# A change to a kernel

A Trainium2 kernel in raw Bass. Each change is traced through the code before it is run; then its result is given, and at the end why.

## The inputs

From the reference program:

~~~python
kernel_name = 'mk_flamingo_gated_d1_seqx_r4_0e168e'
~~~

The reference program's inputs, by name, type and shape:

~~~text
x: float32 [4, 1024, 256]
ctx_1024: float32 [4, 77, 256]
mask_BxS2_if1: int32 [4, 77]
g_xattn: float32 [1]
g_ffn: float32 [1]
L0_xattn_Wq: float32 [256, 256]
L0_xattn_Wk: float32 [256, 256]
L0_xattn_Wv: float32 [256, 256]
L0_xattn_Wo: float32 [256, 256]
L0_ffn_Wr: float32 [48, 256]
L0_ffn_W1: float32 [48, 4, 256, 256]
L0_ffn_b1: float32 [48, 4, 256]
L0_ffn_W2: float32 [48, 4, 256, 64]
L0_ffn_b2: float32 [48, 4, 64]
~~~

## The kernel

This version passes the check below. Parts that the changes do not touch are left out, as marked.

~~~python
from contextlib import ExitStack
import concourse.bass as bass
from concourse import mybir
F32 = mybir.dt.float32
BF16 = mybir.dt.bfloat16
I32 = mybir.dt.int32
U32 = mybir.dt.uint32
ALU = mybir.AluOpType
ACT = mybir.ActivationFunctionType
AX = mybir.AxisListType
one = bass.ds
P = 128
B, N, D = 4, 1024, 256
NK = 77
H, DK = 16, 16
DV = DK + 1
E, S, M, KO = 48, 4, 256, 64
KC = D // P
TOK = B * N
NT = TOK // P
CAP = int(1.5 * TOK / E)
EPS = 1e-5
HH = H // KC
FLAT = HH * NK
BANKS = ((0, 4), (4, 10), (10, 16))
CH = 124
NCH = -(-FLAT // CH)
HALF = N // 2
G2 = 64
LP = G2 + E
LT = 4
GT = LT // 2
NG = NT // LT
NL = 2 * NG
GB = NG // B
SORT = CAP.bit_length() - 1
ROUNDS = CAP // 8
RS = ROUNDS // LT
STEPS = NG * LT
W = 8
LOOPS = E // W
NM = S * 2
MASKED = 1e30
TAKEN = -3e38
GROUPS = ((0, 4), (4, 8), (8, 10))
PIECES = (((0, 4),), ((4, 8), (8, 10)), ((10, 16),))
FEW, MANY = 4, 6
PARTS = FEW + 1
TLAG, SLAG, DLAG, OLAG, GLAG = 1, 2, 3, 4, 5
FIRST_PAIR, LAST_PAIR = 4, NT // 2
SETS = NT // 8
PICK = GLAG + LT
META = 6
AHEAD = 3
ORDERING = [(level, stage, part) for level in range(3) for stage in range(SORT + 1)
            for part in range(2 if stage or level == 1 else 1)]
V_CTX = 1 + KC
V_BIAS = V_CTX + 2
V_VALUES = V_BIAS + 2 + HH + B
V_BLOCKS = V_VALUES + NCH
V_PARAMS = V_BLOCKS + 2
C_IDENT, C_SHIFTED, C_HEADS, C_ALL = 2, 4, 7, 14
C_MERGE = C_ALL + 16
A_GATE = 1
A_KEYS = A_GATE + HH
MERGE_LIM, MERGE_SUM, MERGE_PLACE = 21, 39, 58
def chunk(i):
    a = CH * i
    n = min(CH, FLAT - a)
    return a, n, a // NK, (a + n - 1) // NK - a // NK + 1
def there(k, lag):
    return not isinstance(k, int) or 0 <= k - lag < NT
def past(t, back):
    return not isinstance(t, int) or t >= back
def stat_tiles(k):
    return [k] + [8 + (SETS - 1) * k + i for i in range(SETS - 1)] if k < 8 else []
def apart(eng, s, value):
    value = value if isinstance(value, int) else eng.to_reg(value)
    eng.wait_ge(s["ready"], 1)
    return value
def compare(dve, a, b, n, w, part):
    av, bv = (t[:, 0:n * CAP].rearrange("p (m t w) -> p m t w", t=2, w=w) for t in (a, b))
    return dve.tensor_tensor(bv[:, :, part, :], av[:, :, 0, :], av[:, :, 1, :], (ALU.max, ALU.min)[part])
def build(nc, x, ctx_in, mask, g_xattn, g_ffn, Wq, Wk, Wv, Wo, Wr, W1, b1, W2, b2, out):
    normed = nc.dram_tensor("normed", [TOK, D], F32, kind="Internal").ap()
    table = nc.dram_tensor("table", [E * NL * CAP, 2], F32, kind="Internal").ap()
    out_rows = out.rearrange("b n d -> (b n) d")
    with ExitStack() as ctx:
        def sb(name, shape, dt=F32):
            return ctx.enter_context(nc.sbuf_tensor(name, shape, dt))
        score_ps = ctx.enter_context(nc.psum_tensor("score_ps", [P, 4, 512], F32))
        bank = [ctx.enter_context(nc.psum_tensor(f"bank{i}", [P, 512], F32)) for i in range(4)]
# ... lines 93 to 97 left out
        s = {n: ctx.enter_context(nc.semaphore(n)) for n in names}
        x_in = [ctx.enter_context(nc.semaphore(f"x_in{i}")) for i in range(2 * B)]
        x2_stored = [ctx.enter_context(nc.semaphore(f"x2_stored{i}")) for i in range(2)]
        w_in = [ctx.enter_context(nc.semaphore(f"w_in{i}")) for i in range(W)]
        meta_in = [ctx.enter_context(nc.semaphore(f"meta_in{i}")) for i in range(W)]
        xg_in = [ctx.enter_context(nc.semaphore(f"xg_in{i}")) for i in range(4)]
# ... lines 104 to 123 left out
        probT = sb("probT", [P, 2, KC * NCH, P])
# ... lines 125 to 131 left out
        after = B * D + KC * B * NK
# ... lines 133 to 139 left out
        x2 = sb("x2", [P, 2, D])
        x2T = sb("x2T", [P, 2, KC, P])
        ln1 = [sb(f"ln1_{n}", [P, *w]) for n, w in (("st", (SETS, 6)), ("mv", (NT, 2)), ("var", (NT, 1)),
                                                    ("rstd", (NT, 2)))]
        ln2 = [sb(f"ln2_{n}", [P, 2, w]) for n, w in (("st", 6), ("mv", 2), ("var", 1), ("rstd", 2))]
        logit = sb("logit", [LP, GB * GT * P])
        work = sb("work", [LP, GT * P])
        m8 = sb("m8", [LP, 2, RS, 8])
        i8 = sb("i8", [LP, 2, RS, 8], U32)
        lval = sb("lval", [LP, NG, CAP])
        lidx = sb("lidx", [LP, NG, CAP], BF16)
        logit_by_group = logit[:].rearrange("p (h c) -> p h c", h=GB)
        lval_by_step, lidx_by_step = (a[:].rearrange("p g (s w) -> p (g s) w", s=LT) for a in (lval, lidx))
        w1 = [sb(f"w1_{i}", [P, S, KC, M]) for i in range(W)]
        w2 = [sb(f"w2_{i}", [P, S, 2, KO]) for i in range(W)]
        b2r = [sb(f"b2r_{i}", [P, D]) for i in range(W)]
        slot_of = sb("slot_of", [P, E], U32)
        pick = sb("pick", [P, W], U32)
        meta = sb("meta", [P, W, 2])
        hT = probT[:, :, 0:NM, :]
        xg = [xn[:, 0, :], xn[:, 1, :]] + [qT[:, a].rearrange("p c t -> p (c t)") for a in range(2)]
        xgT, yb, yo = xT, o_sb, x2
        listbase_i = sb("listbase_i", [LP, NG], I32)
        listbase = sb("listbase", [LP, NG])
        slot_i = lval[:, 0, :].bitcast(I32)
        base_i = lval[:, 1, :].bitcast(I32)
        slot_f = sb("slot_f", [LP, CAP])
        base_f = sb("base_f", [LP, CAP])
        both = sb("both", [LP, E])
        lim = sb("lim", [LP, 2])
        wz = sb("wz", [LP, 2])
        counts = sb("counts", [LP, 2, NG])
        cuts = sb("cuts", [LP, 2, NG])
        cnt = sb("cnt", [E, 2, NL])
        cut = sb("cut", [E, 2, NL])
        run = sb("run", [E, 4, NG + NL])
        small = sb("small", [E, 3, NL])
        need, avail, eq = small[:, 0, 0:1], small[:, 1, :], small[:, 2, :]
        free = kblk[0:LP].rearrange("p a f -> p (a f)")
        at = [0]
        def take(n):
            at[0] += n
            return free[:, at[0] - n:at[0]]
        above, at_least, vexp = (take(NG * CAP).rearrange("p (l c) -> p l c", l=NG) for _ in range(3))
        ahead_a, ahead_b = take(3 * CAP), take(3 * CAP)
        sort_a, sort_b = take(CAP), take(CAP)
        lower, expo, place = take(CAP)[0:E], take(CAP)[0:E], take(CAP)
        best = sort_a[0:E]
        ids_f = probT[0:LP].rearrange("p a q t -> p (a q t)")[:, 0:NG * CAP].rearrange("p (l c) -> p l c", l=NG)
        tab = prob[0:LP].rearrange("p a f -> p (a f)")[:, 0:NG * CAP * 2].rearrange("p (l c w) -> p l c w", l=NG, w=2)
        xpairs = xall[:].rearrange("p (n u) d -> p n u d", u=2)
        xt_ps, q_psum = bank[2][:, 0:D], bank[2][:, D:2 * D]
        ot_ps, y_psum = bank[3][:, 0:D], bank[3][:, D:2 * D]
        pv_psum, lg_psum = score_ps[:, 3, 0:H * DV], score_ps[:, 0, 512 - P:]
        h_psum = [score_ps[:, 2 * v:2 * v + 2, :].rearrange("p a (m t) -> p (a m) t", t=P) for v in range(2)]
        def block_ps(i):
            _, n, _, nh = chunk(i)
            to = score_ps[0:n, i, :] if i < 4 else bank[3][0:n, :]
            return to[:, 0:KC * B * DV * nh].rearrange("p (c b w) -> p c b w", c=KC, b=B)
        block = ctx.enter_context(nc.Block())
        @block.sync
        def _(sp):
            def load_x(b, u):
                sp.dma_start(xpairs[:, 4 * b:4 * b + 4, u, :],
                             x[b, u * HALF:(u + 1) * HALF, :].rearrange("(j p) d -> p j d", p=P)
                             ).then_inc(x_in[2 * b + u], 16)
            def load_weights(e, i):
                sp.dma_start(w1[i][:], W1[one(e, 1)][0].rearrange("s (p c) m -> p s c m", c=KC)).then_inc(w_in[i], 16)
                sp.dma_start(w2[i][:], W2[one(e, 1)][0].rearrange("s (p c) k -> p s c k", c=2)).then_inc(w_in[i], 16)
                sp.dma_start(b2r[i][:], b2[one(e, 1)].rearrange("a s k -> a (s k)").broadcast_to([P, D])
                             ).then_inc(w_in[i], 16)
            def store_normed(b, j, u):
                sp.wait_ge(s["x2_ready"], 8 * b + 2 * j + u + 1)
                sp.dma_start(normed[one((8 * b + j + 4 * u) * P, P)], x2[:, u, :]).then_inc(x2_stored[u], 16)
            for dst, src, sem in ((wk, Wk, "wk_in"), (None, None, "ctx_in"), (wv, Wv, "wv_in"), (wq, Wq, "wts_in"),
                                  (wo, Wo, "wts_in")):
# ... lines 216 to 224 left out
            with sp.Fori(0, B) as b:
# ... lines 226 to 228 left out
                for u in range(2):
                    sp.dma_start(out[one(b, 1)][0][u * HALF:(u + 1) * HALF].rearrange("(j p) d -> p j d", p=P),
                                 xpairs[:, one(4 * b, 4), u, :]).then_inc(s["out_stored"], 16)
            with sp.Fori(1, LOOPS) as it:
                for i in range(W):
# ... lines 234 to 238 left out
        def _(pool):
            made = [0]
            def make(ins):
                made[0] += 1
                ins.then_inc(s["consts"], 1)
                pool.wait_ge(s["consts"], made[0])
            def affine(t, compare, fill, base, pattern, channel):
                make(pool.affine_select(out=t, in_=t, compare_op=compare, fill=fill, base=base, pattern=pattern,
                                        channel_multiplier=channel))
# ... lines 248 to 256 left out
            for i, (n, by) in enumerate((("filed", 4), ("taken", 1), ("loaded", 2), ("ready", 1))):
                pool.memset(filler[:, i:i + 1], 0.0).then_inc(s[n], by)
            make(pool.tensor_copy(ident16[:], ident[:]))
            pool.wait_ge(s["v_prep"], V_BIAS)
            for b in range(B):
                make(pool.affine_select(out=bias_tab[:, 2 * b, :], in_=row_bias[:, b, :], compare_op=ALU.is_ge,
                                        fill=MASKED, base=0, pattern=[[-1, NK]], channel_multiplier=1))
            assert made[0] == C_ALL
            make(pool.iota(listbase_i[:], pattern=[[N, B], [GT * P, GB]], base=0, channel_multiplier=0))
            make(pool.iota(listbase_i[G2:LP], pattern=[[N, B], [GT * P, GB]], base=HALF, channel_multiplier=0))
            make(pool.iota(slot_i, pattern=[[1, CAP]], base=0, channel_multiplier=0))
            make(pool.memset(base_f[:], 0.0))
            make(pool.iota(base_i, pattern=[[1, CAP]], base=0, channel_multiplier=NL * CAP))
            make(pool.tensor_copy(listbase[:], listbase_i[:]))
            make(pool.tensor_copy(slot_f[:], slot_i))
            make(pool.tensor_copy(base_f[0:E], base_i[0:E]))
            for t in (both, lim, wz, counts, cuts, run):
                make(pool.memset(t[:], 0.0))
            make(pool.tensor_copy(both[0:E], ident[0:E, 0:E]))
            make(pool.tensor_copy(both[G2:LP], ident[0:E, 0:E]))
            assert made[0] == C_MERGE
            def rstd(n, i, ln, ready, mid, done):
                _, mv, var, to = ln
                pool.wait_ge(s[ready], apart(pool, s, n + 1))
                pool.tensor_scalar(var[:, i, :], mv[:, i, 1:2], EPS, None, ALU.add).then_inc(s[mid], 1)
                pool.wait_ge(s[mid], 2 * n + 1)
                pool.tensor_tensor(to[:, i, 0:1], var[:, i, :], minus_half[:], ALU.pow).then_inc(s[mid], 1)
                pool.wait_ge(s[mid], apart(pool, s, 2 * n + 2))
                pool.tensor_scalar(to[:, i, 1:2], mv[:, i, 0:1], to[:, i, 0:1], -1.0, ALU.mult, ALU.mult
                                   ).then_inc(s[done], 1)
            def file(q, v):
                pool.wait_ge(s["places"], RS * q + RS)
                pool.tensor_copy(lval_by_step[:, one(q, 1), :], m8[:, v:v + 1].rearrange("p a r w -> p a (r w)")
                                 ).then_inc(s["filed"], 1)
                pool.tensor_copy(lidx_by_step[:, one(q, 1), :], i8[:, v:v + 1].rearrange("p a r w -> p a (r w)")
                                 ).then_inc(s["filed"], 1)
            def step(k, u):
                tiles = stat_tiles(k) if isinstance(k, int) else []
                for i, t in enumerate(tiles[0:1]):
                    rstd(SETS * k + i, t, ln1, "aggr1", "var1", "rstd1")
                if past(k, PICK + 1):
                    file(k - PICK - 1, (u + PICK + 1) % 2)
                if there(k, OLAG):
                    rstd(k - OLAG, (u + OLAG) % 2, ln2, "aggr2", "var2", "rstd2")
                for i, t in enumerate(tiles[1:], 1):
                    rstd(SETS * k + i, t, ln1, "aggr1", "var1", "rstd1")
            for k in range(PICK + 1):
                step(k, k % 2)
            with pool.Fori((PICK + 1) // 2, LAST_PAIR) as n:
                for u in range(2):
                    step(2 * n + u, u)
            for k in range(NT, NT + GLAG):
                step(k, k % 2)
            q = NT + GLAG - PICK - 1
            file(q, q % 2)
            assert q + 1 == STEPS - LT
            for q in range(STEPS - LT, STEPS):
                file(q, q % 2)
            pool.wait_ge(s["filed"], 2 * STEPS + 4)
            pool.tensor_tensor(ids_f, lidx[:], listbase[:].rearrange("p (l a) -> p l a", a=1)
                               .broadcast_to([LP, NG, CAP]), ALU.add).then_inc(s["ids_done"], 1)
            pool.wait_ge(s["ids_done"], 1)
            pool.tensor_copy(tab[:, :, :, 0].bitcast(U32), ids_f).then_inc(s["ids_done"], 1)
            def gather_meta(e, i):
                pool.tensor_copy(pick[:, i:i + 1], slot_of[:, one(e, 1)]).then_inc(s["picked"], 1)
                pool.wait_ge(s["picked"], apart(pool, s, e + 1))
                pool.indirect_dma_start(meta[:, i, :], None, table,
                                        bass.IndirectOffsetOnAxis(ap=pick[:, i:i + 1], axis=0)
                                        ).then_inc(meta_in[i], 16)
            def gather_tokens(e, uses, i):
                pool.wait_ge(meta_in[i], apart(pool, s, 16 * uses + 16))
                if past(e, 4):
                    pool.wait_ge(s["xg_ps"], apart(pool, s, e - 3))
                pool.indirect_dma_start(xg[i % 4], None, normed,
                                        bass.IndirectOffsetOnAxis(ap=meta[:, i, 0:1].bitcast(U32), axis=0)
                                        ).then_inc(xg_in[i % 4], 16)
            def scatter(e, i):
                pool.wait_ge(s["yo_ready"], apart(pool, s, e + 1))
                if past(e, 1):
                    pool.wait_ge(s["scattered"], apart(pool, s, 16 * e))
                pool.indirect_dma_start(out_rows, bass.IndirectOffsetOnAxis(ap=meta[:, i, 0:1].bitcast(U32), axis=0),
                                        yo[:, i % 2, :], None, compute_op=ALU.add).then_inc(s["scattered"], 16)
            def expert(it, i, last):
                e = W * it + i
                if not last or i + AHEAD < W:
                    gather_tokens(e + AHEAD, it + (i + AHEAD) // W, (i + AHEAD) % W)
                scatter(e, i)
                if not last or i + META < W:
                    gather_meta(e + META, (i + META) % W)
            pool.wait_ge(s["slots_ready"], 1)
            pool.wait_ge(s["table_stored"], 32)
            for u in range(2):
                pool.wait_ge(x2_stored[u], 16 * NT // 2)
            pool.wait_ge(s["out_stored"], 16 * 2 * B)
            for e in range(AHEAD):
# ... lines 352 to 365 left out
        def _(dve):
            prep = [0]
            def link(ins, more=False):
                prep[0] += 1
                ins.then_inc(s["v_prep"], 1)
                if not more:
                    dve.wait_ge(s["v_prep"], prep[0])
# ... lines 373 to 395 left out
            def prepare_rest():
                for i in range(NCH):
                    if i in (0, 3):
                        dve.wait_ge(s["p_prep"], 5 if i else 4)
                    _, n, _, nh = chunk(i)
                    link(dve.tensor_copy(vblk[0:n].rearrange("p b (c i) w -> p c b i w", c=KC)[:, :, :, i, 0:nh * DV],
# ... lines 402 to 405 left out
                link(dve.tensor_copy(b1T[:].rearrange("p n c -> p c n"),
                                     bank[1][:, 0:2 * E * S].rearrange("p (c n) -> p c n", c=2)))
                assert prep[0] == V_PARAMS
                dve.wait_ge(s["a_prep"], A_GATE)
            def load_logits(g):
                dve.wait_ge(s["lg_sb"], LT * g + LT)
                dve.wait_ge(s["taken"], ROUNDS * g + 1)
                dve.tensor_copy(work[:].rearrange("p (a c) -> p a c", a=1), logit_by_group[:, one(g % GB, 1), :]
                                ).then_inc(s["loaded"], 1)
            def most_of(q, v, rr, first=False):
                if first:
                    dve.wait_ge(s["loaded"], apart(dve, s, q // LT + 3))
                else:
                    dve.wait_ge(s["taken"], apart(dve, s, RS * q + rr + 1))
                if rr == 0:
                    dve.wait_ge(s["filed"], apart(dve, s, 2 * q + 2))
                dve.max(m8[:, v, rr, :], work[:]).then_inc(s["eight"], 1)
            def places_of(q, v, rr):
                dve.wait_ge(s["eight"], apart(dve, s, RS * q + rr + 1))
                dve.max_index(i8[:, v, rr, :], m8[:, v, rr, :], work[:]).then_inc(s["places"], 1)
            def take_out(q, v, rr):
                dve.wait_ge(s["places"], apart(dve, s, RS * q + rr + 1))
                dve.match_replace(work[:], m8[:, v, rr, :], work[:], TAKEN).then_inc(s["taken"], 1)
            def statistics(k, places):
                for i in places:
                    if k:
                        dve.wait_ge(s["aggr1"], SETS * (k - 1) + i + 1)
                    dve.bn_stats(ln1[0][:, i, :], xall[:, stat_tiles(k)[i], :]).then_inc(s["stat1"], 1)
                for i in places:
                    dve.wait_ge(s["stat1"], SETS * k + i + 1)
                    dve.bn_aggr(ln1[1][:, stat_tiles(k)[i], :], ln1[0][:, i, :]).then_inc(s["aggr1"], 1)
            def step(k, u):
                q, vq = k - PICK, (u + PICK) % 2
                picking = past(k, PICK)
                first = picking and (u - PICK) % LT == 0
                t, v = k - SLAG, (u + SLAG) % 2
                if there(k, SLAG):
                    many = score_ps[:, 1:3, 0:MANY * NK].rearrange("p q (h k) -> p q h k", h=MANY)
                    few = score_ps[:, 0, 0:FEW * NK].rearrange("p (h k) -> p h k", h=FEW)
                    p = prob[:, v, FEW * NK:].rearrange("p (q h k) -> p q h k", q=2, h=MANY)
                    dve.wait_ge(s["s_ps"], t + 1)
                    dve.tensor_reduce(top[:, v, 0:FEW], few, AX.X, ALU.min).then_inc(s["top_done"], 1)
                if first:
                    load_logits(q // LT)
                if picking:
                    most_of(q, vq, 0, first)
                if there(k, SLAG):
                    dve.tensor_reduce(top[:, v, FEW:].rearrange("p (q h) -> p q h", q=2), many, AX.X, ALU.min
                                      ).then_inc(s["top_done"], 1)
                if picking:
                    places_of(q, vq, 0)
                if there(k, SLAG):
                    dve.wait_ge(s["top_done"], 2 * t + 2)
                    if past(t, 2):
                        dve.wait_ge(s["pt_ps"], 3 * (t - 1))
                    dve.tensor_tensor(p, top[:, v, FEW:].rearrange("p (q h a) -> p q h a", q=2, a=1)
                                      .broadcast_to([P, 2, MANY, NK]), many, ALU.subtract).then_inc(s["s_sub"], 1)
                if picking:
                    take_out(q, vq, 0)
                if picking:
                    most_of(q, vq, 1)
                    places_of(q, vq, 1)
                    take_out(q, vq, 1)
                    most_of(q, vq, 2)
                t, v = k - DLAG, (u + DLAG) % 2
                if there(k, DLAG):
                    pv = pv_psum.rearrange("p (h d) -> p h d", d=DV)
                    inverse = den[:, v, :].rearrange("p (h a) -> p h a", a=1)
                    dve.wait_ge(s["pv_ps"], t + 1)
                    dve.reciprocal(inverse, pv[:, :, DK:DV]).then_inc(s["den_done"], 1)
                if picking:
                    places_of(q, vq, 2)
                if there(k, DLAG):
                    dve.wait_ge(s["den_done"], t + 1)
                    if past(t, 2):
                        dve.wait_ge(s["oT_ps"], t - 1)
                    dve.tensor_tensor(o_sb[:, v, :].rearrange("p (h d) -> p h d", d=DK), pv[:, :, 0:DK],
                                      inverse.broadcast_to([P, H, DK]), ALU.mult).then_inc(s["o_ready"], 1)
                if picking:
                    take_out(q, vq, 2)
                    most_of(q, vq, 3)
                t, v = k - OLAG, (u + OLAG) % 2
                if there(k, OLAG):
                    dve.wait_ge(s["y_ps"], t + 1)
                    dve.scalar_tensor_tensor(out=xall[:, one(t, 1), :], in0=y_psum.rearrange("p (a d) -> p a d", a=1),
                                             scalar=gate[:, 0:1], in1=xall[:, one(t, 1), :], op0=ALU.mult,
                                             op1=ALU.add).then_inc(s["x1_ready"], 1)
                if picking:
                    places_of(q, vq, 3)
                if there(k, OLAG):
                    dve.wait_ge(s["x1_ready"], apart(dve, s, t + 1))
                    dve.bn_stats(ln2[0][:, v, :], xall[:, one(t, 1), :]).then_inc(s["stat2"], 1)
                if picking:
                    take_out(q, vq, 3)
                if there(k, OLAG):
                    dve.wait_ge(s["stat2"], apart(dve, s, t + 1))
                    dve.bn_aggr(ln2[1][:, v, :], ln2[0][:, v, :]).then_inc(s["aggr2"], 1)
            for k in range(3 * LT):
                if k < 8:
                    if k in (0, 2):
                        for i in (range(4), None, range(4, 2 * B))[k]:
                            dve.wait_ge(x_in[i], 16)
                    statistics(k, range(1))
                if k == 2:
                    prepare_rest()
                step(k, k % LT)
                if k < 8:
                    statistics(k, range(1, SETS))
            with dve.Fori(3, NT // LT) as n:
                for u in range(LT):
                    step(LT * n + u, u)
            for k in range(NT, NT + GLAG):
                step(k, k % LT)
            def order_some(i):
                level, stage, part = ORDERING[i]
                if part == 0 and i:
                    dve.wait_ge(s["premerge"], i)
                a, b = (ahead_a, ahead_b) if stage % 2 else (ahead_b, ahead_a)
                n = (3, 2, 1)[level]
                if stage:
                    ins = compare(dve, a, b, n, CAP >> stage, part)
                elif level == 0:
                    ins = dve.tensor_tensor(b[:].rearrange("p (n c) -> p n c", n=n), lval[:, 0:6:2, :],
                                            lval[:, 1:6:2, ::-1], ALU.max)
                elif part == 0:
                    ins = dve.tensor_tensor(b[:, 0:CAP], a[:, 0:CAP], a[:, CAP:2 * CAP][:, ::-1], ALU.max)
                else:
                    ins = dve.tensor_tensor(b[:, CAP:2 * CAP], a[:, 2 * CAP:3 * CAP], lval[:, 6, ::-1], ALU.max)
                ins.then_inc(s["premerge"], 1)
            dve.wait_ge(s["filed"], 2 * (STEPS - LT) + 4)
            done = 0
            for r in range(ROUNDS):
                q, rr = STEPS - LT + r // RS, r % RS
                if r == 0:
                    load_logits(NG - 1)
                for pick in (most_of, places_of, take_out):
                    if pick is most_of:
                        pick(q, q % 2, rr, r == 0)
                    else:
                        pick(q, q % 2, rr)
                    if done < len(ORDERING):
                        order_some(done)
                        done += 1
            merged = [0]
            def then(ins, more=False):
                merged[0] += 1
                ins.then_inc(s["merge"], 1)
                if not more:
                    dve.wait_ge(s["merge"], merged[0])
            dve.wait_ge(s["premerge"], len(ORDERING))
            dve.wait_ge(s["filed"], 2 * STEPS + 4)
            dve.wait_ge(s["consts"], C_MERGE)
            then(dve.tensor_tensor(sort_a, ahead_b[:, 0:CAP], lval[:, NG - 1, ::-1], ALU.max))
            for stage in range(SORT):
# ... lines 560 to 573 left out
            def by_list(t, half):
                return t[:].rearrange("p k (b u h) -> p k b u h", b=B, u=2)[:, :, :, half, :]
            def of_half(t, half):
                return t[G2 * half:G2 * half + E].rearrange("p k (b h) -> p k b h", b=B)
# ... lines 578 to 580 left out
            def sums(a, b, to):
                w = 1
                while w < NL:
                    if 2 * w == NL:
                        dst = to
                    else:
                        dst = run[:, b, NG:]
                    then(dve.tensor_tensor(dst, run[:, a, NG:], run[:, a, NG - w:NG + NL - w], ALU.add))
                    a, b = b, a
                    w *= 2
# ... lines 591 to 600 left out
            assert merged[0] == MERGE_SUM, merged[0]
            then(dve.scalar_tensor_tensor(out=avail, in0=avail, scalar=0.0, in1=eq, op0=ALU.max, op1=ALU.min))
            then(dve.tensor_tensor(run[:, 2, NG:], avail, gt, ALU.add))
            then(dve.tensor_scalar(cut[:, 1, :], run[:, 2, NG:], -1.0, float(CAP), ALU.mult, ALU.add), True)
            sums(2, 3, cut[:, 0, :])
            for half in range(2):
                then(dve.tensor_copy(of_half(cuts, half), by_list(cut, half)), half == 0)
            for g in range(NG):
                then(dve.tensor_scalar(above[:, g, :], slot_f[:], cuts[:, 0, g:g + 1], cuts[:, 1, g:g + 1], ALU.is_ge,
                                       ALU.mult), g + 1 < NG)
            then(dve.tensor_reduce(place, above.rearrange("p l c -> p c l"), AX.X, ALU.add))
            then(dve.tensor_tensor(place, place, base_f[:], ALU.add))
            assert merged[0] == MERGE_PLACE, merged[0]
            dve.wait_ge(s["turn"], 1)
            dve.tensor_copy(slot_of[:], bank[0][:, 0:E]).then_inc(s["slots_ready"], 1)
            def turned(e, v):
                dve.wait_ge(s["xg_ps"], e + 1)
                dve.tensor_copy(xgT[:, v, :, :], bank[2][:, D * v:D * v + D].rearrange("p (c t) -> p c t", c=KC)
                                ).then_inc(s["xg_sb"], 1)
            def weigh(e, i):
                dve.wait_ge(s["y2_ps"], e + 1)
                dve.tensor_tensor(yb[:, i % 2, :], bank[3 - 2 * (i % 2)][:, 0:D], b2r[i][:], ALU.add
                                  ).then_inc(s["yb_done"], 1)
                dve.wait_ge(s["yb_done"], e + 1)
                if past(e, 2):
                    dve.wait_ge(s["scattered"], 16 * (e - 1))
                dve.tensor_scalar(yo[:, i % 2, :], yb[:, i % 2, :], meta[:, i, 1:2], None, ALU.mult
                                  ).then_inc(s["yo_ready"], 1)
            def expert(it, i, last):
                if not last or i + 1 < W:
                    turned(W * it + i + 1, (i + 1) % 2)
                weigh(W * it + i, i)
# ... lines 633 to 641 left out
        def _(act):
# ... lines 643 to 656 left out
            for h in range(HH):
                act.activation(keys[:, :, 1, h, :], score_ps[:, 3, 0:B * NK].rearrange("p (b k) -> p b k", b=B),
                               ACT.Copy, scale=head_of[:, h:h + 1]).then_inc(s["a_prep"], 1)
            def normalise(t, u, ln, i, to, done):
                act.activation(to[:, u:u + 1, :], xall[:, one(t, 1), :], ACT.Identity, bias=ln[3][:, i, 1:2],
                               scale=ln[3][:, i, 0:1]).then_inc(s[done], 1)
            def step(k, u):
                def turn_out(t, v, ready, src, dst, done, scale=1.0):
                    act.wait_ge(s[ready], t + 1)
                    act.activation(dst[:, v, :, :], src.rearrange("p (c t) -> p c t", c=KC), ACT.Copy, scale=scale
                                   ).then_inc(s[done], 1)
                def probs_out(g):
                    t, v = k - DLAG, (u + DLAG) % 2
                    q0, q1 = GROUPS[g]
                    act.wait_ge(s["pt_ps"], 3 * t + g + 1)
                    act.activation(probT[0:CH, v, q0:q1, :], bank[g % 2][0:CH, 0:P * (q1 - q0)]
                                   .rearrange("p (q t) -> p q t", t=P), ACT.Copy).then_inc(s["pt_sb"], 1)
                if there(k, TLAG):
                    turn_out(k - TLAG, (u + TLAG) % 2, "xT_ps", xt_ps, xT, "xT_sb")
                if there(k, DLAG):
                    probs_out(0)
                    probs_out(1)
                if there(k, TLAG):
                    turn_out(k - TLAG, (u + TLAG) % 2, "q_ps", q_psum, qT, "q_sb", -DK ** -0.5)
                if there(k, DLAG):
                    probs_out(2)
                if there(k, OLAG):
                    turn_out(k - OLAG, (u + OLAG) % 2, "oT_ps", ot_ps, oT, "oT_sb")
                if there(k, SLAG):
                    t, v = k - SLAG, (u + SLAG) % 2
                    act.wait_ge(s["top_done"], 2 * t + 1)
                    if past(t, 2):
                        act.wait_ge(s["pt_ps"], 3 * (t - 1))
                    for h in range(FEW):
                        act.activation(prob[:, v, h * NK:(h + 1) * NK], score_ps[:, 0, h * NK:(h + 1) * NK], ACT.Exp,
                                       bias=top[:, v, h:h + 1], scale=-1.0).then_inc(s["p_exp"], 1)
                if there(k, GLAG):
                    t, v = k - GLAG, (u + GLAG) % 2
                    if past(t, 2):
                        act.wait_ge(s["x2T_ps"], t - 1)
                        act.wait_ge(x2_stored[v], 8 * (t - v))
                    act.wait_ge(s["rstd2"], t + 1)
                    normalise(t, v, ln2, v, x2, "x2_ready")
                if there(k, GLAG):
                    turn_out(k - GLAG, (u + GLAG) % 2, "x2T_ps", xt_ps, x2T, "x2T_sb")
                if there(k, SLAG):
                    t, v = k - SLAG, (u + SLAG) % 2
                    act.wait_ge(s["s_sub"], t + 1)
                    act.activation(prob[:, v, FEW * NK:], prob[:, v, FEW * NK:], ACT.Exp).then_inc(s["p_exp"], 1)
                if there(k, 0):
                    if past(k, 2):
                        act.wait_ge(s["xT_ps"], k - 1)
                    act.wait_ge(s["rstd1"], SETS * min(k, 8 - 1) + 1 if isinstance(k, int) and k < 8 else NT)
                    normalise(k, u, ln1, one(k, 1), xn, "xn_ready")
                if there(k, GLAG):
                    t, v = k - GLAG, (u + GLAG) % 2
                    act.wait_ge(s["lg_ps"], t + 1)
                    if past(t, 8):
                        act.wait_ge(s["loaded"], t // LT + 1)
                    j = t // 2 % 4
                    act.activation(logit[G2 * v:G2 * v + E, one(j * P, P)], lg_psum[G2 * v:G2 * v + E, :], ACT.Copy
                                   ).then_inc(s["lg_sb"], 1)
# ... lines 719 to 726 left out
            act.activation(expo, best, ACT.Exp, bias=lim[0:E, 1:2], accum_out=wz[0:E, 1:2]).then_inc(s["exp_done"], 1)
            act.activation(vexp, lval[:], ACT.Exp, bias=lim[:, 1:2]).then_inc(s["exp_done"], 1)
            act.wait_ge(s["exp_done"], 2)
            act.wait_ge(s["merge"], MERGE_SUM)
# ... lines 731 to 738 left out
            def expert(it, i):
                e = W * it + i
                for m in range(NM):
                    act.wait_ge(s["h_ps"], 2 * e + m // 4 + 1)
                    if m == 0 and past(e, 2):
                        act.wait_ge(s["y2_ps"], e - 1)
                    act.activation(hT[:, i % 2, m, :], h_psum[i % 2][:, m, :], ACT.Gelu,
                                   bias=b1T[:].rearrange("p n c -> p (n c)")[:, one(NM * e + m, 1)]
                                   ).then_inc(s["h_act"], 1)
# ... lines 748 to 754 left out
        def _(pe):
# ... lines 756 to 794 left out
            mm.then_inc(s["p_prep"], 1)
            def turn(dst, src, v, done):
                for c in range(KC):
                    mm = pe.transpose(dst[:, c * P:(c + 1) * P], src[:, v, c * P:(c + 1) * P], ident[:])
                mm.then_inc(s[done], 1)
            def turn_probs(k, u, g):
                t, v = k - DLAG, (u + DLAG) % 2
# ... lines 802 to 813 left out
            def step(k, u):
# ... lines 815 to 886 left out
                if there(k, GLAG):
# ... lines 888 to 891 left out
                    if there(k, SLAG):
                        pe.wait_ge(s["p_exp"], PARTS * (k - SLAG) + FEW)
                    for i in range(KC):
                        mm = pe.matmul(lg_psum[G2 * v:G2 * v + E, :], wrT[:, i, :], x2T[:, v, i, :],
                                       start=(i == 0), stop=(i == KC - 1))
                    mm.then_inc(s["lg_ps"], 1)
            for k in range(2 * FIRST_PAIR):
                if k == SLAG:
                    pe.wait_ge(s["v_prep"], V_PARAMS)
                    pe.wait_ge(s["consts"], C_ALL)
                step(k, k % 2)
            with pe.Fori(FIRST_PAIR, LAST_PAIR) as n:
# ... lines 904 to 907 left out
            pe.wait_ge(s["merge"], MERGE_PLACE)
            pe.matmul(bank[0][:, 0:E], place, both[:], start=True, stop=True).then_inc(s["turn"], 1)
            def turn_tokens(e, uses, i):
                pe.wait_ge(xg_in[i % 4], 16 * uses + 16)
                if past(e, 2):
                    pe.wait_ge(s["xg_sb"], e - 1)
                for c in range(KC):
                    mm = pe.transpose(bank[2][:, D * (i % 2) + c * P:D * (i % 2) + (c + 1) * P], xg[i % 4][:, c::2],
                                      ident[:])
                mm.then_inc(s["xg_ps"], 1)
# ... lines 918 to 930 left out
            def output(e, i):
                v = i % 2
                if past(e, 2):
                    pe.wait_ge(s["yb_done"], e - 1)
                pe.wait_ge(s["h_act"], NM * e + NM)
                for m in range(NM):
                    sl, c = divmod(m, 2)
                    mm = pe.matmul(bank[3 - 2 * v][:, KO * sl:KO * (sl + 1)], hT[:, v, m, :],
                                   w2[i][:, sl, c, :], start=(c == 0), stop=(c == 1))
                mm.then_inc(s["y2_ps"], 1)
            def expert(it, i, last):
                e = W * it + i
                hidden(it, i, 0)
                if past(e, 1):
                    output(e - 1, (i - 1) % W)
                if not last or i + 1 < W:
                    turn_tokens(e + 1, 2 * it + (i + 1) // 4, i + 1)
                hidden(it, i, 1)
# ... lines 949 to 957 left out
_INS = ["x", "ctx_1024", "mask_BxS2_if1", "g_xattn", "g_ffn", "L0_xattn_Wq", "L0_xattn_Wk", "L0_xattn_Wv",
        "L0_xattn_Wo", "L0_ffn_Wr", "L0_ffn_W1", "L0_ffn_b1", "L0_ffn_W2", "L0_ffn_b2"]
def kernel(**inputs):
# ... lines 961 to 966 left out
    for name in _INS:
        a = _np.ascontiguousarray(inputs[name])
        arrays[f"in_{name}_dram"] = a
        args.append(nc.dram_tensor(f"in_{name}_dram", a.shape, _mybir.dt.from_np(a.dtype), kind="ExternalInput").ap())
    args.append(nc.dram_tensor("out_0_dram", (B, N, D), F32, kind="ExternalOutput").ap())
# ... lines 972 to 975 left out
~~~

## The check

Each version is built for the chip and then run in the instruction-level simulator with its race detector on. The run must end, and the outputs must be finite and agree with the reference within bounds. A version can fail by a data race, a semaphore race, a deadlock, NaN or inf, wrong values, a read of memory that it has not written, or a refusal by the build. The simulator fills memory that was never written with NaN and refuses most reads of bytes that still belong to an earlier tile.

## Change 1, to the kernel above

~~~diff
--- before.py
+++ after.py
@@ -52,15 +52,16 @@
 PICK = GLAG + LT
 META = 6
 AHEAD = 3
-ORDERING = [(level, stage, part) for level in range(3) for stage in range(SORT + 1)
-            for part in range(2 if stage or level == 1 else 1)]
+ORDERING = list(enumerate((level, stage, part) for level in range(3) for stage in range(SORT + 1)
+                          for part in range(2 if stage or level == 1 else 1)))
 V_CTX = 1 + KC
 V_BIAS = V_CTX + 2
 V_VALUES = V_BIAS + 2 + HH + B
 V_BLOCKS = V_VALUES + NCH
 V_PARAMS = V_BLOCKS + 2
 C_IDENT, C_SHIFTED, C_HEADS, C_ALL = 2, 4, 7, 14
-C_MERGE = C_ALL + 16
+C_READY = C_ALL + 11
+C_MERGE = C_READY + 5
 A_GATE = 1
 A_KEYS = A_GATE + HH
 MERGE_LIM, MERGE_SUM, MERGE_PLACE = 21, 39, 58
@@ -143,7 +144,7 @@
                                                     ("rstd", (NT, 2)))]
         ln2 = [sb(f"ln2_{n}", [P, 2, w]) for n, w in (("st", 6), ("mv", 2), ("var", 1), ("rstd", 2))]
         logit = sb("logit", [LP, GB * GT * P])
-        work = sb("work", [LP, GT * P])
+        work = sb("work", [LP, 3, GT * P])
         m8 = sb("m8", [LP, 2, RS, 8])
         i8 = sb("i8", [LP, 2, RS, 8], U32)
         lval = sb("lval", [LP, NG, CAP])
@@ -161,10 +162,9 @@
         xgT, yb, yo = xT, o_sb, x2
         listbase_i = sb("listbase_i", [LP, NG], I32)
         listbase = sb("listbase", [LP, NG])
-        slot_i = lval[:, 0, :].bitcast(I32)
-        base_i = lval[:, 1, :].bitcast(I32)
-        slot_f = sb("slot_f", [LP, CAP])
-        base_f = sb("base_f", [LP, CAP])
+        late = probT[0:LP].rearrange("p a q t -> p (a q t)")
+        ids_f = late[:, 0:NG * CAP].rearrange("p (l c) -> p l c", l=NG)
+        slot_i, base_i, slot_f, base_f = (late[:, NG * CAP + i * CAP:NG * CAP + (i + 1) * CAP] for i in range(4))
         both = sb("both", [LP, E])
         lim = sb("lim", [LP, 2])
         wz = sb("wz", [LP, 2])
@@ -185,7 +185,6 @@
         sort_a, sort_b = take(CAP), take(CAP)
         lower, expo, place = take(CAP)[0:E], take(CAP)[0:E], take(CAP)
         best = sort_a[0:E]
-        ids_f = probT[0:LP].rearrange("p a q t -> p (a q t)")[:, 0:NG * CAP].rearrange("p (l c) -> p l c", l=NG)
         tab = prob[0:LP].rearrange("p a f -> p (a f)")[:, 0:NG * CAP * 2].rearrange("p (l c w) -> p l c w", l=NG, w=2)
         xpairs = xall[:].rearrange("p (n u) d -> p n u d", u=2)
         xt_ps, q_psum = bank[2][:, 0:D], bank[2][:, D:2 * D]
@@ -264,17 +263,12 @@
             assert made[0] == C_ALL
             make(pool.iota(listbase_i[:], pattern=[[N, B], [GT * P, GB]], base=0, channel_multiplier=0))
             make(pool.iota(listbase_i[G2:LP], pattern=[[N, B], [GT * P, GB]], base=HALF, channel_multiplier=0))
-            make(pool.iota(slot_i, pattern=[[1, CAP]], base=0, channel_multiplier=0))
-            make(pool.memset(base_f[:], 0.0))
-            make(pool.iota(base_i, pattern=[[1, CAP]], base=0, channel_multiplier=NL * CAP))
             make(pool.tensor_copy(listbase[:], listbase_i[:]))
-            make(pool.tensor_copy(slot_f[:], slot_i))
-            make(pool.tensor_copy(base_f[0:E], base_i[0:E]))
             for t in (both, lim, wz, counts, cuts, run):
                 make(pool.memset(t[:], 0.0))
             make(pool.tensor_copy(both[0:E], ident[0:E, 0:E]))
             make(pool.tensor_copy(both[G2:LP], ident[0:E, 0:E]))
-            assert made[0] == C_MERGE
+            assert made[0] == C_READY
             def rstd(n, i, ln, ready, mid, done):
                 _, mv, var, to = ln
                 pool.wait_ge(s[ready], apart(pool, s, n + 1))
@@ -310,6 +304,12 @@
             q = NT + GLAG - PICK - 1
             file(q, q % 2)
             assert q + 1 == STEPS - LT
+            make(pool.iota(slot_i.bitcast(I32), pattern=[[1, CAP]], base=0, channel_multiplier=0))
+            make(pool.iota(base_i.bitcast(I32), pattern=[[1, CAP]], base=0, channel_multiplier=NL * CAP))
+            make(pool.memset(base_f, 0.0))
+            make(pool.tensor_copy(slot_f, slot_i.bitcast(I32)))
+            make(pool.tensor_copy(base_f[0:E], base_i[0:E].bitcast(I32)))
+            assert made[0] == C_MERGE
             for q in range(STEPS - LT, STEPS):
                 file(q, q % 2)
             pool.wait_ge(s["filed"], 2 * STEPS + 4)
@@ -409,23 +409,34 @@
                 dve.wait_ge(s["a_prep"], A_GATE)
             def load_logits(g):
                 dve.wait_ge(s["lg_sb"], LT * g + LT)
-                dve.wait_ge(s["taken"], ROUNDS * g + 1)
-                dve.tensor_copy(work[:].rearrange("p (a c) -> p a c", a=1), logit_by_group[:, one(g % GB, 1), :]
-                                ).then_inc(s["loaded"], 1)
-            def most_of(q, v, rr, first=False):
-                if first:
+                dve.wait_ge(s["places"], ROUNDS * g)
+                dve.tensor_copy(work[:, 0:1, :], logit_by_group[:, one(g % GB, 1), :]).then_inc(s["loaded"], 1)
+            def most_of(q, at, rr):
+                r, v = RS * at + rr, at % 2
+                if r == 0:
                     dve.wait_ge(s["loaded"], apart(dve, s, q // LT + 3))
                 else:
-                    dve.wait_ge(s["taken"], apart(dve, s, RS * q + rr + 1))
+                    dve.wait_ge(s["taken"], apart(dve, s, (ROUNDS - 1) * (q // LT) + r + 1))
                 if rr == 0:
                     dve.wait_ge(s["filed"], apart(dve, s, 2 * q + 2))
-                dve.max(m8[:, v, rr, :], work[:]).then_inc(s["eight"], 1)
-            def places_of(q, v, rr):
+                dve.max(m8[:, v, rr, :], work[:, r % 3, :]).then_inc(s["eight"], 1)
+            def take_out(q, at, rr):
+                r, v = RS * at + rr, at % 2
+                if r + 1 == ROUNDS:
+                    return places_of(q, at, rr)
+                if r > 1:
+                    dve.wait_ge(s["places"], apart(dve, s, RS * q + rr - 1))
                 dve.wait_ge(s["eight"], apart(dve, s, RS * q + rr + 1))
-                dve.max_index(i8[:, v, rr, :], m8[:, v, rr, :], work[:]).then_inc(s["places"], 1)
-            def take_out(q, v, rr):
-                dve.wait_ge(s["places"], apart(dve, s, RS * q + rr + 1))
-                dve.match_replace(work[:], m8[:, v, rr, :], work[:], TAKEN).then_inc(s["taken"], 1)
+                dve.match_replace(work[:, (r + 1) % 3, :], m8[:, v, rr, :], work[:, r % 3, :], TAKEN
+                                  ).then_inc(s["taken"], 1)
+            def places_of(q, at, rr):
+                if rr < 0:
+                    q, at, rr = q - 1, at - 1, rr + RS
+                r, v = RS * at + rr, at % 2
+                if r < 0:
+                    return
+                dve.wait_ge(s["eight"], apart(dve, s, RS * q + rr + 1))
+                dve.max_index(i8[:, v, rr, :], m8[:, v, rr, :], work[:, r % 3, :]).then_inc(s["places"], 1)
             def statistics(k, places):
                 for i in places:
                     if k:
@@ -435,9 +446,9 @@
                     dve.wait_ge(s["stat1"], SETS * k + i + 1)
                     dve.bn_aggr(ln1[1][:, stat_tiles(k)[i], :], ln1[0][:, i, :]).then_inc(s["aggr1"], 1)
             def step(k, u):
-                q, vq = k - PICK, (u + PICK) % 2
+                q, at = k - PICK, (u - PICK) % LT
                 picking = past(k, PICK)
-                first = picking and (u - PICK) % LT == 0
+                draining = isinstance(k, int) and k >= NT + SLAG
                 t, v = k - SLAG, (u + SLAG) % 2
                 if there(k, SLAG):
                     many = score_ps[:, 1:3, 0:MANY * NK].rearrange("p q (h k) -> p q h k", h=MANY)
@@ -445,45 +456,53 @@
                     p = prob[:, v, FEW * NK:].rearrange("p (q h k) -> p q h k", q=2, h=MANY)
                     dve.wait_ge(s["s_ps"], t + 1)
                     dve.tensor_reduce(top[:, v, 0:FEW], few, AX.X, ALU.min).then_inc(s["top_done"], 1)
-                if first:
-                    load_logits(q // LT)
                 if picking:
-                    most_of(q, vq, 0, first)
+                    if at == 0:
+                        load_logits(q // LT)
+                    most_of(q, at, 0)
                 if there(k, SLAG):
                     dve.tensor_reduce(top[:, v, FEW:].rearrange("p (q h) -> p q h", q=2), many, AX.X, ALU.min
                                       ).then_inc(s["top_done"], 1)
+                if draining:
+                    order_some()
                 if picking:
-                    places_of(q, vq, 0)
+                    take_out(q, at, 0)
                 if there(k, SLAG):
                     dve.wait_ge(s["top_done"], 2 * t + 2)
                     if past(t, 2):
                         dve.wait_ge(s["pt_ps"], 3 * (t - 1))
                     dve.tensor_tensor(p, top[:, v, FEW:].rearrange("p (q h a) -> p q h a", q=2, a=1)
                                       .broadcast_to([P, 2, MANY, NK]), many, ALU.subtract).then_inc(s["s_sub"], 1)
+                if draining:
+                    order_some()
                 if picking:
-                    take_out(q, vq, 0)
-                if picking:
-                    most_of(q, vq, 1)
-                    places_of(q, vq, 1)
-                    take_out(q, vq, 1)
-                    most_of(q, vq, 2)
+                    most_of(q, at, 1)
+                    places_of(q, at, -1)
+                    if draining:
+                        order_some()
+                    take_out(q, at, 1)
+                    places_of(q, at, 0)
+                    most_of(q, at, 2)
+                    places_of(q, at, 1)
+                    take_out(q, at, 2)
+                    if draining:
+                        order_some()
                 t, v = k - DLAG, (u + DLAG) % 2
                 if there(k, DLAG):
                     pv = pv_psum.rearrange("p (h d) -> p h d", d=DV)
                     inverse = den[:, v, :].rearrange("p (h a) -> p h a", a=1)
                     dve.wait_ge(s["pv_ps"], t + 1)
                     dve.reciprocal(inverse, pv[:, :, DK:DV]).then_inc(s["den_done"], 1)
+                elif draining:
+                    order_some()
                 if picking:
-                    places_of(q, vq, 2)
+                    most_of(q, at, 3)
                 if there(k, DLAG):
                     dve.wait_ge(s["den_done"], t + 1)
                     if past(t, 2):
                         dve.wait_ge(s["oT_ps"], t - 1)
                     dve.tensor_tensor(o_sb[:, v, :].rearrange("p (h d) -> p h d", d=DK), pv[:, :, 0:DK],
                                       inverse.broadcast_to([P, H, DK]), ALU.mult).then_inc(s["o_ready"], 1)
-                if picking:
-                    take_out(q, vq, 2)
-                    most_of(q, vq, 3)
                 t, v = k - OLAG, (u + OLAG) % 2
                 if there(k, OLAG):
                     dve.wait_ge(s["y_ps"], t + 1)
@@ -491,15 +510,39 @@
                                              scalar=gate[:, 0:1], in1=xall[:, one(t, 1), :], op0=ALU.mult,
                                              op1=ALU.add).then_inc(s["x1_ready"], 1)
                 if picking:
-                    places_of(q, vq, 3)
+                    places_of(q, at, 2)
                 if there(k, OLAG):
                     dve.wait_ge(s["x1_ready"], apart(dve, s, t + 1))
                     dve.bn_stats(ln2[0][:, v, :], xall[:, one(t, 1), :]).then_inc(s["stat2"], 1)
+                elif draining:
+                    order_some()
                 if picking:
-                    take_out(q, vq, 3)
+                    take_out(q, at, 3)
                 if there(k, OLAG):
                     dve.wait_ge(s["stat2"], apart(dve, s, t + 1))
                     dve.bn_aggr(ln2[1][:, v, :], ln2[0][:, v, :]).then_inc(s["aggr2"], 1)
+            ordering = iter(ORDERING)
+            def order_some():
+                i, (level, stage, part) = next(ordering, (None, (None, None, None)))
+                if i is None:
+                    return
+                if i == 0:
+                    dve.wait_ge(s["filed"], 2 * (STEPS - 2 * LT) + 4)
+                elif part == 0:
+                    dve.wait_ge(s["premerge"], i)
+                a, b = (ahead_a, ahead_b) if stage % 2 else (ahead_b, ahead_a)
+                n = (3, 2, 1)[level]
+                if stage:
+                    ins = compare(dve, a, b, n, CAP >> stage, part)
+                elif level == 0:
+                    ins = dve.tensor_tensor(b[:].rearrange("p (n c) -> p n c", n=n), lval[:, 0:6:2, :],
+                                            lval[:, 1:6:2, ::-1], ALU.max)
+                elif part == 0:
+                    ins = dve.tensor_tensor(b[:, 0:CAP], a[:, 0:CAP], a[:, CAP:2 * CAP][:, ::-1], ALU.max)
+                else:
+                    dve.wait_ge(s["filed"], 2 * (STEPS - LT) + 4)
+                    ins = dve.tensor_tensor(b[:, CAP:2 * CAP], a[:, 2 * CAP:3 * CAP], lval[:, 6, ::-1], ALU.max)
+                ins.then_inc(s["premerge"], 1)
             for k in range(3 * LT):
                 if k < 8:
                     if k in (0, 2):
@@ -516,36 +559,16 @@
                     step(LT * n + u, u)
             for k in range(NT, NT + GLAG):
                 step(k, k % LT)
-            def order_some(i):
-                level, stage, part = ORDERING[i]
-                if part == 0 and i:
-                    dve.wait_ge(s["premerge"], i)
-                a, b = (ahead_a, ahead_b) if stage % 2 else (ahead_b, ahead_a)
-                n = (3, 2, 1)[level]
-                if stage:
-                    ins = compare(dve, a, b, n, CAP >> stage, part)
-                elif level == 0:
-                    ins = dve.tensor_tensor(b[:].rearrange("p (n c) -> p n c", n=n), lval[:, 0:6:2, :],
-                                            lval[:, 1:6:2, ::-1], ALU.max)
-                elif part == 0:
-                    ins = dve.tensor_tensor(b[:, 0:CAP], a[:, 0:CAP], a[:, CAP:2 * CAP][:, ::-1], ALU.max)
-                else:
-                    ins = dve.tensor_tensor(b[:, CAP:2 * CAP], a[:, 2 * CAP:3 * CAP], lval[:, 6, ::-1], ALU.max)
-                ins.then_inc(s["premerge"], 1)
-            dve.wait_ge(s["filed"], 2 * (STEPS - LT) + 4)
-            done = 0
-            for r in range(ROUNDS):
-                q, rr = STEPS - LT + r // RS, r % RS
-                if r == 0:
-                    load_logits(NG - 1)
-                for pick in (most_of, places_of, take_out):
-                    if pick is most_of:
-                        pick(q, q % 2, rr, r == 0)
-                    else:
-                        pick(q, q % 2, rr)
-                    if done < len(ORDERING):
-                        order_some(done)
-                        done += 1
+            load_logits(NG - 1)
+            for at in range(LT):
+                for rr in range(RS):
+                    q = STEPS - LT + at
+                    most_of(q, at, rr)
+                    places_of(q, at, rr - 1)
+                    take_out(q, at, rr)
+                    order_some()
+                    order_some()
+            assert next(ordering, None) is None
             merged = [0]
             def then(ins, more=False):
                 merged[0] += 1
@@ -606,10 +629,10 @@
             for half in range(2):
                 then(dve.tensor_copy(of_half(cuts, half), by_list(cut, half)), half == 0)
             for g in range(NG):
-                then(dve.tensor_scalar(above[:, g, :], slot_f[:], cuts[:, 0, g:g + 1], cuts[:, 1, g:g + 1], ALU.is_ge,
+                then(dve.tensor_scalar(above[:, g, :], slot_f, cuts[:, 0, g:g + 1], cuts[:, 1, g:g + 1], ALU.is_ge,
                                        ALU.mult), g + 1 < NG)
             then(dve.tensor_reduce(place, above.rearrange("p l c -> p c l"), AX.X, ALU.add))
-            then(dve.tensor_tensor(place, place, base_f[:], ALU.add))
+            then(dve.tensor_tensor(place, place, base_f, ALU.add))
             assert merged[0] == MERGE_PLACE, merged[0]
             dve.wait_ge(s["turn"], 1)
             dve.tensor_copy(slot_of[:], bank[0][:, 0:E]).then_inc(s["slots_ready"], 1)
~~~

### Trace

1. Diff in order:
   - `ORDERING` becomes an enumerated list. `C_READY` is added and `C_MERGE = C_READY + 5`.
   - `work` grows from [112,256] to [112,3,256].
   - `slot_i`, `base_i`, `slot_f` and `base_f` move into `late`, a view of `probT`; `ids_f` is defined earlier.
   - Pool builds those constants after `file(27)`.
   - `load_logits` waits on `places`. `most_of`, `take_out` and `places_of` rotate over three `work` slots, and `taken` rises 15 times per group.
   - `step` reorders the picks and calls `order_some` when `draining`. The tail loop is rewritten, and the merge operands lose `[:]`.

2. Numbers: CAP=128, NT=32, NG=8, NL=16, SORT=7, ROUNDS=16, RS=4, STEPS=32, PICK=9, LP=112.

3. Do the constants agree? Pool makes 2 iotas, 1 copy, 6 memsets and 2 copies, 11 in all, so `made` is 25 = `C_READY`. Five more give 30 = `C_MERGE`, the old value 14+16. DVE waits for `C_MERGE` before the merge.

4. Does the new home overlap live data? `probT` has 2·10·128 = 2560 floats per partition. `ids_f` takes 0..1023, `slot_i` 1024..1151, `base_i` 1152..1279, `slot_f` 1280..1407 and `base_f` 1408..1535, all disjoint. `base_f` is cleared on all 112 partitions, then 0:48 is copied; each `make` waits for completion. Bitcasts are between 4-byte types.

5. Is `probT` free when Pool writes it? Pool is past `file(27)`, which waits `places` ≥ 112. DVE reaches that in step 36, after step 34 waited `pv_ps` ≥ 32 for tile 31. The product for tile 31 has then consumed `probT`, and `probs_out` came before it. `hT` for odd experts covers 1280..2303, but experts need `slots_ready`, which follows `turn`, which follows `MERGE_PLACE`, the last printed reader of `base_f`. The PE lines that read `probT` are left out.

6. `taken` has 1 from the filler plus 15 per finished group. Before round r of group g it is 1+15g+r, and `most_of` waits `(ROUNDS - 1) * (q // LT) + r + 1`, the same. In round 15 `take_out` calls only `places_of`. Reaching the value needs the filler and every earlier replace, so no alternative increment meets it.

7. Is a `work` slot overwritten while read? Round r reads slot r%3 and writes (r+1)%3.
   - The writer of round r's slot is round r+2, which waits `places` ≥ R+1 (global index R), so max_index R is complete. Max R completed through `eight`, and replace R through the `taken` wait of round r+1.
   - r=2 waits `places` ≥ 16g+1, protecting slot 0 from index 0.
   - r=0 and r=1 skip that wait. Slots 1 and 2 were last read in rounds 13 and 14, and `load_logits` waited `places` ≥ 16g.
   - The load writes slot 0, last read by round 15's index (15%3=0), covered by the same wait. For g=0 the wait is 0, which passes, and slot 0 has no earlier user.

8. Do those same-queue waits have their increments issued first? In a step, take 0 needs `places` ≥ 4q−1, given by `places_of(q-1,2)` in the previous step. Take 1 needs 4q, given by `places_of(q, at, -1)` just above. Take 2 needs 4q+1, from places 0. Take 3 needs 4q+2, from places 1. At `at`=0, rr=−1 gives r=−1 and returns; round 15 was indexed at once in the step before. At k=9, u=1, (1−9)%4=0. At k=12, u=0, at=3 and q=3. At k=36, at=3 and q=27. In the tail, take R follows places R−1, so R−2 is present.

9. Each index is issued once: steps up to 36 give 112, the tail 16, total 128, as `file(31)` requires.

10. Does the late index of rr=3 starve Pool? `file(q)` now needs DVE step q+10, mid-step, when at<3. Pool calls it in its own step q+10, having already issued the `rstd2` of step q+9 that Act consumes in step q+10. DVE's `filed` ≥ 2q+2 needs `file(q-2)`, whose last index was issued in the preceding step at the latest. For q=30, `file(28)` needs `places` 116, issued at q=29, rr=0. No cycle closes on the printed lines.

11. Are `m8` and `i8` safe? Parity `at % 2` equals q%2 since q=4g+at. Rewriting parity v at q waits for `file(q-2)`, which needed all of q−2's indices. Replace of (q−2,3) completed through `taken`. The index of (q−1,3) touches the other parity.

12. How many merge steps run? Levels give 15+16+15 = 46. Draining calls are 4 at k=34 (DLAG and OLAG still there), 5 at k=35 and 6 at k=36, sum 15. The tail adds 32, total 47, so `assert next(ordering, None) is None` holds.

13. Are merge inputs ready? Item 0 waits `filed` ≥ 52, which is `file(23)`, covering lists 0..5. The level-1 part reading `lval[:, 6]` waits 60, `file(27)`. Part 0 of each stage waits `premerge` ≥ i, so all earlier items have completed; part 1 writes a disjoint half. Stage 7 ends in `ahead_b`, which the following stage 0 and the final `sort_a` read.

14. `ahead_a` and `ahead_b` lie in `kblk`, now written from k=34. Could the score matmuls still read it? Tile 31's scores belong to step 33, where DVE waits `s_ps` ≥ 32 before reducing. The PE line reading `kblk` is left out, but that count is waited on before the first write.

15. Names: `order_some` and `ordering` are bound before the first `step` call; inside `Fori`, `draining` is false. Local `at` shadows the outer list, but `take` keeps its own scope. `work[:, 0:1, :]` and the logit view are both [112,1,256]; the 256-element 2-D operands for max, index and replace stay in SBUF at the same start partition. No PSUM access is added.

16. `q // LT` now appears at every u: with q=4n+u−9 and n≥3 it is nonnegative. Extra `apart` calls take more register values; the Trainium skill does not give a register limit. Space grows by 2048 B for `work` and shrinks by 1024 B for the two removed tensors, net 1 KiB per partition; the total cannot be formed because allocations are left out.

17. Forecast: no fault found. The riskiest access is the early write to `kblk`, closed by `dve.wait_ge(s["s_ps"], t + 1)` at t=31; next is slot reuse in `work`, closed by the `places` wait in `take_out`. Residual risk is the 1 KiB growth and the register count. The version should pass.

Verdict before the run: it passes the check (chance of passing: 84 in 100).

### Result

The version passed the check.

## Why change 1 passed

A near version deadlocked:

~~~text
DeadlockException: Deadlock detected!
simulate(): machine quiescent with 16 timeline(s) still parked — deadlock:
  The program has branches, so an instruction said to be still to come may never run.
  Core 0: DVE is stuck at I-2891 (EventSemaphore, just before kernel.py:578): premerge (Sem148) is 44 and must be >= 46. Everything found on this core that adds to it has run; DVE I-2888 (TensorTensor, kernel.py:84) is the last in program order.
  Core 0: ACT is stuck at I-3656 (Activation, kernel.py:747): merge (Sem150) is 0 and must be >= 21. DVE I-2892 (TensorTensor, kernel.py:578) would add 1, but comes 1 instruction after I-2891, where DVE is stuck; 57 more instructions would add to it.
[cut]
~~~

From that version to this one:

~~~diff
--- before.py
+++ after.py
@@ -486,4 +486,6 @@
                     places_of(q, at, 1)
                     take_out(q, at, 2)
+                    if draining:
+                        order_some()
                 t, v = k - DLAG, (u + DLAG) % 2
                 if there(k, DLAG):
@@ -567,4 +569,5 @@
                     order_some()
                     order_some()
+            assert next(ordering, None) is None
             merged = [0]
             def then(ins, more=False):
~~~

The easiest place to break was the share-out of the merge's comparisons. `ORDERING` holds 15 + 16 + 15 = 46 items, and `dve.wait_ge(s["premerge"], len(ORDERING))` needs all 46 increments. `order_some()` issues at most one item per call, so the calls must number at least 46. Draining covers k = 34, 35 and 36. With the call after `take_out(q, at, 2)` these steps make 4, 5 and 6 calls, 15 in all; the tail makes 16 · 2 = 32, giving 47.

The near version lacks that call: 3 + 4 + 5 + 32 = 44. Its message says the same: `premerge` "is 44 and must be >= 46", with everything that adds to it already run. ACT, waiting for `merge` 21, is parked behind DVE. It also lacked `assert next(ordering, None) is None`, which would have stopped construction with items left over (not run). The deciding rule, that a wait on a semaphore whose increments each add 1 needs as many increments as it names, follows from the code and message.

The other large risk, reuse of `work`, is closed by `dve.wait_ge(s["places"], apart(dve, s, RS * q + rr - 1))`: round r+2 overwrites round r's slot only after its index is done. `load_logits` waits `places` at `ROUNDS * g` for slot 0.

The trace in hindsight. Step 12 decided it: 46 items against 15 + 32 = 47 calls, matching the near version's 44 once three calls are removed. Steps 7 and 8 closed the three-slot rotation of `work`, and recount correctly. 

Steps 5 and 14 rested partly on left-out PE lines that read `probT` and `kblk`. The pass settles these for the simulator, along with step 16's doubts about the 1 KiB growth and the register count. It settles nothing about timing on a chip.

To carry over. When work from a list is spread over conditional call sites and a later wait names the list's length, count the calls that really fire, step by step, against that length; a final assert that the list is empty turns a shortfall into a construction error.
